# A change to a kernel

A Trainium2 kernel in Tile. Each change is traced through the code before it is run; then its result is given, and at the end why.

## The inputs

From the reference program:

~~~python
kernel_name = 'mk_gnn_ffn_d1_gnn_r16_0cce89'
~~~

The reference program's inputs, by name, type and shape:

~~~text
x: float32 [3125, 256]
src: int32 [103125]
dst: int32 [103125]
edge_weight1: float32 [103125, 1]
L0_gnn_mW1: float32 [513, 256]
L0_gnn_mb1: float32 [256]
L0_gnn_ln_g: float32 [256]
L0_gnn_ln_b: float32 [256]
L0_gnn_mW2: float32 [256, 256]
L0_gnn_mb2: float32 [256]
L0_gnn_uW1: float32 [512, 256]
L0_gnn_ub1: float32 [256]
L0_gnn_uW2: float32 [256, 256]
L0_gnn_ub2: float32 [256]
L0_ffn_attention_mask: float32 [8, 1, 1, 256]
L0_ffn_wr: float32 [256, 1]
L0_ffn_br: float32 [1]
L0_ffn_w1: float32 [256, 1024]
L0_ffn_b1: float32 [1024]
L0_ffn_w2: float32 [1024, 256]
L0_ffn_b2: float32 [256]
~~~

## The kernel

This version passes the check below.

~~~python
from contextlib import ExitStack
import concourse.bass as bass
import concourse.tile as tile
from concourse import mybir
from concourse._compat import with_exitstack
F32 = mybir.dt.float32
F16 = mybir.dt.float16
I16 = mybir.dt.int16
I32 = mybir.dt.int32
AF = mybir.ActivationFunctionType
ALU = mybir.AluOpType
PSUM = bass.MemoryType.PSUM
DRAM = bass.MemoryType.DRAM
N, D, E = 3125, 256, 103125
EPS = 1e-5
KK = 1561
NBN, NB = 62, 51
CAP = 17
BT = [CAP] * 50 + [8]
TILES = [(k, t) for k in range(NB) for t in range(BT[k])]
NT = len(TILES)
LN, EC = 125, 825
SC, NS = 30, 28
ROUNDS = [(0, 14), (14, 28)]
RUN, JR = 4, 1024
CAPR = CAP * 128 // RUN
MAINR = NT * 128 // RUN
SPILLR = NS * JR
DUMP = MAINR + SPILLR
NROWS = DUMP + NS * JR
MAGIC = 12582912.0
DOFF = 1562
class Kit:
    pass
def rsqrt_steps(nc, v, u, r):
    V = nc.vector
    c = 1 - 2.2e-4
    return [
        lambda: V.tensor_scalar(u.bitcast(I32), v.bitcast(I32), 0.5, float(0x1FBB4F2E - 2 * (1 << 23)),
                                op0=ALU.mult, op1=ALU.add),
        lambda: V.reciprocal(r, u),
        lambda: V.scalar_tensor_tensor(r, v, c / 16, r, op0=ALU.mult, op1=ALU.mult),
        lambda: V.scalar_tensor_tensor(u, u, c, r, op0=ALU.mult, op1=ALU.add),
        lambda: V.reciprocal(r, u),
        lambda: V.scalar_tensor_tensor(r, v, 4.0 / 16, r, op0=ALU.mult, op1=ALU.mult),
        lambda: V.tensor_add(u, u, r),
        lambda: V.reciprocal(r, u),
    ]
def rsqrt(nc, pool, v, P, n, nm):
    u = pool.tile([P, n], F32, name=nm + "u")
    r = pool.tile([P, n], F32, name=nm + "r")
    for f in rsqrt_steps(nc, v, u, r):
        f()
    return r
def iota(nc, t, pattern, base, cm):
    nc.gpsimd.iota(t, pattern=pattern, base=base, channel_multiplier=cm, allow_small_or_imprecise_dtypes=True)
def constants(tc, g, cp):
    nc = tc.nc
    V = nc.vector
    ia = cp.tile([128, 128], I32, name="ia")
    nc.gpsimd.iota(ia, pattern=[[1, 128]], base=0, channel_multiplier=-1)
    g.ia = ia
    g.idf = cp.tile([128, 128], F32, name="idf")
    V.tensor_scalar(g.idf, ia, 0.0, None, op0=ALU.is_equal)
    g.idh = cp.tile([128, 128], F16, name="idh")
    V.tensor_copy(g.idh, g.idf)
    g.iota1 = cp.tile([128, 64], F16, name="iota1")
    iota(nc, g.iota1, [[1, 64]], 1, 0)
    V.memset(g.iota1[:, NBN:], -1.0)
    pr = cp.tile([128, 2], F32, name="pr")
    iota(nc, pr[:, 0:1], [[0, 1]], 1, 1)
    g.pid = cp.tile([128, 1], F32, name="pid")
    V.tensor_scalar(pr[:, 1:2], pr[:, 0:1], 64.5, -64.0, op0=ALU.is_gt, op1=ALU.mult)
    V.tensor_add(pr[:, 0:1], pr[:, 0:1], pr[:, 1:2])
    V.tensor_scalar(pr[:, 1:2], pr[:, 0:1], NBN + 0.5, -100.0, op0=ALU.is_gt, op1=ALU.mult)
    V.tensor_add(g.pid, pr[:, 0:1], pr[:, 1:2])
def w2_prep(tc, g, cp, mW2, mb2, ln_g, ln_b):
    nc = tc.nc
    V = nc.vector
    with tc.tile_pool(name="w2p", bufs=1) as p, tc.tile_pool(name="w2ps", bufs=1, space=PSUM) as ps:
        w = p.tile([128, 2, 256], F32, name="w2w")
        nc.sync.dma_start(w, mW2.rearrange("(c p) n -> p c n", p=128))
        gb = p.tile([128, 2, 2], F32, name="w2g")
        nc.scalar.dma_start(gb[:, :, 0], ln_g.rearrange("(c p) -> p c", p=128))
        nc.scalar.dma_start(gb[:, :, 1], ln_b.rearrange("(c p) -> p c", p=128))
        b2 = p.tile([1, 256], F32, name="w2b")
        nc.scalar.dma_start(b2, mb2[None, :])
        d = p.tile([128, 2, 1], F32, name="w2l")
        V.tensor_sub(d, gb[:, :, 1:2], gb[:, :, 0:1])
        lb = p.tile([128, 2, 128], F32, name="w2lb")
        V.tensor_copy(lb, d.to_broadcast([128, 2, 128]))
        on = p.tile([1, 128], F32, name="w2on")
        V.memset(on, 1.0)
        u = ps.tile([128, 256], F32, name="w2u")
        for c in range(2):
            nc.tensor.matmul(u, lb[:, c, :], w[:, c, :], start=(c == 0), stop=False)
        nc.tensor.matmul(u, on, b2, start=False, stop=True)
        us = p.tile([128, 256], F32, name="w2us")
        V.tensor_scalar(us, u, 1.0 / 256, None, op0=ALU.mult)
        ws = p.tile([128, 2, 256], F32, name="w2s")
        for c in range(2):
            V.scalar_tensor_tensor(ws[:, c, :], w[:, c, :], gb[:, c, 0:1], us, op0=ALU.mult, op1=ALU.add)
        g.W2h = cp.tile([128, 2, 256], F16, name="W2h")
        g.W2l = cp.tile([128, 2, 256], F16, name="W2l")
        V.tensor_copy(g.W2h, ws)
        V.tensor_sub(g.W2l, ws, g.W2h)
def node_prologue(tc, g, cp, ex, x, mW1, mb1, ub2, Bd, xhd):
    nc = tc.nc
    V = nc.vector
    P = lambda n, b, **kw: ex.enter_context(tc.tile_pool(name=n, bufs=b, **kw))
    c1 = P("npc", 1)
    p = P("np", 2)
    ps = P("nps", 1, space=PSUM)
    W = c1.tile([128, 4, 256], F32, name="W1")
    nc.sync.dma_start(W, mW1[0:512].rearrange("(c p) n -> p c n", p=128))
    r2 = c1.tile([2, 256], F32, name="r2")
    nc.scalar.dma_start(r2[0:1], mb1[None, :])
    nc.scalar.dma_start(r2[1:2], mW1[512:513])
    ub = c1.tile([125, 256], F32, name="ub2")
    nc.scalar.dma_start(ub, bass.AP(tensor=ub2.tensor, offset=ub2.offset, ap=[[0, 125], [1, 256]]))
    ii = c1.tile([2, 64], I32, name="l2i")
    nc.gpsimd.iota(ii, pattern=[[1, 64]], base=0, channel_multiplier=-NBN)
    l2 = c1.tile([2, 64], F32, name="l2")
    la = c1.tile([2, 64], F32, name="l2a")
    V.tensor_scalar(l2, ii, 0.0, None, op0=ALU.is_ge)
    V.tensor_scalar(la, ii, float(NBN), None, op0=ALU.is_lt)
    V.tensor_mul(l2, l2, la)
    nid = c1.tile([128, 64], F16, name="nid")
    V.tensor_scalar(nid[64:128], g.ia[64:128, 64:128], 0.0, -1.0, op0=ALU.is_equal, op1=ALU.mult)
    def bin_rows(k):
        n = min(NBN, N - k * NBN)
        ap = ps.tile([128, 256], F32, name="apt")
        for o in (0, 64):
            nc.tensor.matmul(ap[o:o + 64], l2, r2, start=True, stop=True)
        for c in range(2):
            for o in (0, 64):
                nc.tensor.matmul(ap[o:o + n], g.hT[:, c, k * NBN:k * NBN + n], W[:, c, :], start=False, stop=True,
                                 skip_group_check=True)
        nc.scalar.copy(g.T[:, k, :], ap)
        nc.tensor.matmul(ap[64:128], nid[64:128], g.T[64:128, k, :], start=False, stop=True, skip_group_check=True)
        nc.scalar.copy(g.T[64:128, k, :], ap[64:128])
    k = 0
    for t in range(25):
        j = t % 3
        if j == 0:
            n = min(3, 25 - t)
            xa = p.tile([125, 3, 256], F32, name="xa", bufs=1)
            nc.sync.dma_start(xa[:, :n], x.rearrange("(t p) d -> p t d", p=125)[:, t:t + n])
            st = p.tile([125, 3, 2], F32, name="nst")
            v = p.tile([125, 3], F32, name="nv")
            nb = p.tile([125, 3], F32, name="nnb")
            for i in range(n):
                s6 = p.tile([125, 6], F32, name="s6")
                V.bn_stats(s6, xa[:, i])
                V.bn_aggr(st[:, i], s6)
            V.tensor_scalar(v[:, :n], st[:, :n, 1], EPS, None, op0=ALU.add)
            r = rsqrt(nc, p, v[:, :n], 125, n, "nr")
            V.scalar_tensor_tensor(nb[:, :n], st[:, :n, 0], -1.0, r, op0=ALU.mult, op1=ALU.mult)
        h = p.tile([125, 256], F32, name="h")
        nc.scalar.activation(h, xa[:, j], AF.Identity, bias=nb[:, j:j + 1], scale=r[:, j:j + 1])
        xh = p.tile([125, 256], F32, name="xh", bufs=1)
        nc.gpsimd.tensor_add(xh, h, xa[:, j])
        nc.gpsimd.tensor_add(xh, xh, ub)
        nc.sync.dma_start(xhd[t * 125:(t + 1) * 125], xh)
        tp = ps.tile([128, 2, 125], F32, name="tp")
        for c in range(2):
            nc.tensor.transpose(tp[:, c, :], h[:, c * 128:(c + 1) * 128], g.idf[:125, :125])
        nc.scalar.copy(g.hT[:, :, t * 125:(t + 1) * 125], tp)
        bp = ps.tile([125, 256], F32, name="bp")
        for c in range(2):
            nc.tensor.matmul(bp, g.hT[:, c, t * 125:(t + 1) * 125], W[:, 2 + c, :], start=(c == 0), stop=(c == 1))
        bs = p.tile([125, 256], F32, name="bs", bufs=1)
        nc.scalar.copy(bs, bp)
        nc.sync.dma_start(Bd[t * 125:(t + 1) * 125], bs)
        while k < NB and min((k + 1) * NBN, N) <= (t + 1) * 125:
            bin_rows(k)
            k += 1
class Sort:
    def __init__(self, tc, g, ex, src, dst, d2, table):
        self.tc, self.g, self.table = tc, g, table
        self.src = src.rearrange("(p c) -> p c", p=LN)
        self.dst = dst.rearrange("(p c) -> p c", p=LN)
        self.d2 = d2.rearrange("(p c) o -> p (c o)", p=LN)
        nc = tc.nc
        V = nc.vector
        P = lambda n, b, **kw: ex.enter_context(tc.tile_pool(name=n, bufs=b, **kw))
        self.c1 = c1 = P("so_c", 1)
        self.w = P("so_w", 1)
        self.oh = P("so_oh", 2)
        self.rc = P("so_rc", 2)
        self.pa = P("so_pa", 2, space=PSUM)
        self.pm = P("so_pm", 1, space=PSUM)
        zr = c1.tile([128, 384], I32, name="zr")
        nc.gpsimd.memset(zr, 0)
        tv = table[:DUMP].rearrange("r w -> (r w)")
        o, tot = 0, DUMP * 12 // 128
        while o < tot:
            m = 384 if tot - o >= 384 else tot - o
            n = min(4, (tot - o) // m)
            nc.sync.dma_start(tv[o * 128:(o + n * m) * 128].rearrange("(p n f) -> p n f", p=128, n=n),
                              zr[:, None, :m].to_broadcast([128, n, m]))
            o += n * m
        NB1 = NB + 1
        self.SL = c1.tile([128, 128], F16, name="SL")
        V.tensor_scalar(self.SL, g.ia, 0.0, None, op0=ALU.is_gt)
        self.U = c1.tile([128, 128], F32, name="U")
        V.tensor_copy(self.U, self.SL)
        self.nsh = c1.tile([128, 128], F32, name="nsh")
        V.tensor_scalar(self.nsh, g.ia, 1.0, -1.0, op0=ALU.is_equal, op1=ALU.mult)
        self.on = c1.tile([NB1, NB1], F32, name="on")
        V.memset(self.on, 1.0)
        self.ek = c1.tile([128, 2 * NB1], F16, name="ek")
        V.memset(self.ek, 0.0)
        V.memset(self.ek[:, NB1:NB1 + 1], 1.0)
        pi = c1.tile([128, NB], I32, name="pi")
        nc.gpsimd.iota(pi, pattern=[[-1, NB]], base=0, channel_multiplier=1)
        self.pat = c1.tile([128, NB], F16, name="pat")
        pt2 = c1.tile([128, NB], F16, name="pt2")
        V.tensor_scalar(self.pat, pi, 0.0, 64.0, op0=ALU.is_equal, op1=ALU.mult)
        V.tensor_scalar(pt2, pi, 64.0, None, op0=ALU.is_equal)
        V.tensor_add(self.pat, self.pat, pt2)
        self.iL = c1.tile([128, 128, SC], F16, name="iL")
        iota(nc, self.iL, [[1, 128], [0, SC]], 0, 0)
        self.iJ = c1.tile([116, JR], F16, name="iJ")
        iota(nc, self.iJ, [[1, JR]], 0, 0)
        self.jj = c1.tile([128, 8], F32, name="jj")
        iota(nc, self.jj, [[128, 8]], 0, 1)
        self.kb = c1.tile([NB1, NS], F32, name="kb")
        self.cap = c1.tile([NB1, NS], F32, name="cap")
        kd = c1.tile([NB1, NS], F32, name="kd")
        kp = c1.tile([NB1, NS], F32, name="kp")
        iota(nc, self.kb, [[0, NS]], 0, CAPR)
        iota(nc, kd, [[JR, NS]], DUMP, 0)
        iota(nc, kp, [[0, NS]], 0, 1)
        V.tensor_scalar(self.cap, kp, float(NB), None, op0=ALU.is_equal)
        V.tensor_sub(kd, kd, self.kb)
        V.tensor_mul(kd, kd, self.cap)
        V.tensor_add(self.kb, self.kb, kd)
        V.tensor_scalar(self.cap, kp, float(NB - 1), float((BT[NB - 1] - CAP) * 128 // RUN), op0=ALU.is_equal,
                        op1=ALU.mult)
        V.tensor_scalar(self.cap, self.cap, float(CAPR), None, op0=ALU.add)
        self.car = c1.tile([NB1, 2], F32, name="car")
        V.memset(self.car, 0.0)
    def prefix(self, x, n, nm):
        V = self.tc.nc.vector
        t = [self.w.tile([NB + 1, n], F32, name=nm + "%d" % i) for i in range(2)]
        d, i = 1, 0
        while d < n:
            y = t[i]
            V.tensor_copy(y[:, :d], x[:, :d])
            V.tensor_add(y[:, d:], x[:, d:], x[:, :n - d])
            x, d, i = y, 2 * d, 1 - i
        return x
    def round(self, s0, s1):
        tc, g, nc = self.tc, self.g, self.tc.nc
        V, w, pm = nc.vector, self.w, self.pm
        NB1 = NB + 1
        ns = s1 - s0
        C = ns * SC
        ec = min(EC, s1 * SC) - s0 * SC
        H = C // 2
        cs = slice(s0 * SC, s0 * SC + ec)
        srci = w.tile([LN, C], I32, name="srci")
        dsti = w.tile([LN, C], I32, name="dsti")
        d2f = w.tile([LN, C], F32, name="d2f")
        nc.sync.dma_start(srci[:, :ec], self.src[:, cs])
        nc.scalar.dma_start(dsti[:, :ec], self.dst[:, cs])
        nc.scalar.dma_start(d2f[:, :ec], self.d2[:, cs])
        bn = w.tile([LN, C], F16, name="bn")
        F = [w.tile([LN, C], F16, name="fld%d" % i) for i in range(4)]
        if ec < C:
            V.memset(bn[:, ec:], -1.0)
            for f in F:
                V.memset(f[:, ec:], 0.0)
        s1_ = w.tile([LN, C], F32, name="s1")
        t = w.tile([LN, C], F32, name="t")
        V.tensor_scalar(s1_[:, :ec], srci[:, :ec], 1.0, None, op0=ALU.add)
        V.tensor_scalar(t[:, :ec], s1_[:, :ec], 1.0 / NBN, (0.5 - 1.0) / NBN - 0.5, op0=ALU.mult, op1=ALU.add)
        V.tensor_scalar(t[:, :ec], t[:, :ec], MAGIC, MAGIC, op0=ALU.add, op1=ALU.subtract)
        V.tensor_copy(bn[:, :ec], t[:, :ec])
        V.scalar_tensor_tensor(F[2][:, :ec], t[:, :ec], -float(NBN), s1_[:, :ec], op0=ALU.mult, op1=ALU.add)
        V.tensor_scalar(F[3][:, :ec], dsti[:, :ec], -float(DOFF), None, op0=ALU.add)
        MK = w.tile([LN, NB, C], F16, name="MK")
        cnt = w.tile([NB1, ns, SC], F32, name="cnt")
        ct = self.pa.tile([NB1, 2, 512], F32, name="pa")
        for k in range(NB):
            V.tensor_scalar(MK[:, k], bn, float(k), None, op0=ALU.is_equal)
            for h in range(2):
                nc.tensor.matmul(ct[:, h, :H], self.ek[:LN, NB1 - k:2 * NB1 - k], MK[:, k, h * H:(h + 1) * H],
                                 start=(k == 0), stop=(k == NB - 1))
        V.tensor_copy(cnt.rearrange("k s c -> k (s c)").rearrange("k (h c) -> k h c", h=2), ct[:, :, :H])
        ab = [w.tile([NB1, ns, SC], F32, name="pf%d" % i) for i in range(2)]
        x, d, i = cnt, 1, 0
        while d < SC:
            y = ab[i]
            V.tensor_copy(y[:, :, :d], x[:, :, :d])
            V.tensor_add(y[:, :, d:], x[:, :, d:], x[:, :, :SC - d])
            x, d, i = y, 2 * d, 1 - i
        inc, exc = x, ab[i]
        S = lambda nm: w.tile([NB1, ns], F32, name=nm)
        r = S("r")
        V.tensor_scalar(r, inc[:, :, SC - 1], 1.0 / RUN, (RUN - 1.0) / RUN - 0.375, op0=ALU.mult, op1=ALU.add)
        V.tensor_scalar(r, r, MAGIC, MAGIC, op0=ALU.add, op1=ALU.subtract)
        V.tensor_sub(exc, inc, cnt)
        sp = pm.tile([NB1, 4, ns], F32, name="sp")
        nc.tensor.matmul(sp[:, 0], self.U[:NB1, :NB1], r, start=True, stop=True)
        ro = S("ro")
        V.tensor_copy(ro, sp[:, 0])
        V.scalar_tensor_tensor(exc, ro[:, :, None].to_broadcast([NB1, ns, SC]), float(RUN), exc, op0=ALU.mult,
                               op1=ALU.add)
        ST = w.tile([128, C], F16, name="ST")
        V.memset(ST, 0.0)
        exf = exc.rearrange("k s c -> k (s c)")
        q = inc.rearrange("k s c -> k (s c)")
        V.tensor_scalar(q, exf, 1.0 / 64, 0.5 / 64 - 0.5, op0=ALU.mult, op1=ALU.add)
        V.tensor_scalar(q, q, MAGIC, MAGIC, op0=ALU.add, op1=ALU.subtract)
        V.tensor_copy(ST[:NB], q[:NB])
        V.scalar_tensor_tensor(ST[64:64 + NB], q[:NB], -64.0, exf[:NB], op0=ALU.mult, op1=ALU.add)
        m = s1_
        V.memset(m, float(RUN * JR))
        for k in range(NB):
            R = self.pa.tile([LN, 2, 512], F32, name="pa")
            for h in range(2):
                nc.tensor.matmul(R[:, h, :H], self.SL[:LN, :LN], MK[:, k, h * H:(h + 1) * H], start=True, stop=False)
                nc.tensor.matmul(R[:, h, :H], self.pat[:115, k:k + 1].to_broadcast([115, LN]),
                                 ST[:115, h * H:(h + 1) * H], start=False, stop=True)
            V.copy_predicated(m.rearrange("p (h c) -> p h c", h=2),
                              MK[:, k].rearrange("p (h c) -> p h c", h=2).bitcast(I16), R[:, :, :H])
        pre = S("pre")
        inr = self.prefix(r, ns, "pr")
        V.tensor_sub(pre, inr, r)
        V.tensor_scalar(pre, pre, self.car[:, 0:1], None, op0=ALU.add)
        V.tensor_add(self.car[:, 0:1], self.car[:, 0:1], inr[:, ns - 1:ns])
        room = S("room")
        V.tensor_sub(room, self.cap[:, s0:s1], pre)
        V.tensor_scalar(room, room, 0.0, None, op0=ALU.max)
        V.tensor_tensor(room, room, r, op=ALU.min)
        sr = S("sr")
        V.tensor_sub(sr, r, room)
        ins = self.prefix(sr, ns, "sq")
        nc.tensor.matmul(sp[:, 1, 0:1], self.U[:NB1, :NB1], ins[:, ns - 1:ns], start=True, stop=True)
        nc.tensor.matmul(sp[:, 2, 0:1], self.on, ins[:, ns - 1:ns], start=True, stop=True)
        l1, l2 = S("l1"), S("l2_")
        brk = w.tile([116, ns], F32, name="brk")
        V.memset(brk, 1.0e6)
        V.tensor_copy(brk[:NB1], ro)
        V.tensor_add(l1, self.kb[:, s0:s1], pre)
        V.tensor_sub(l1, l1, ro)
        V.tensor_add(room, ro, room)
        V.tensor_copy(brk[64:64 + NB], room[:NB])
        V.tensor_sub(l2, ins, sr)
        V.tensor_scalar(l2, l2, sp[:, 1, 0:1], float(MAINR), op0=ALU.add, op1=ALU.add)
        V.tensor_scalar(l2, l2, self.car[:, 1:2], None, op0=ALU.add)
        V.tensor_sub(l2, l2, room)
        V.tensor_add(self.car[:, 1:2], self.car[:, 1:2], sp[:, 2, 0:1])
        nc.tensor.matmul(sp[:, 3], g.idf[:NB1, :NB1], l1, start=True, stop=False)
        nc.tensor.matmul(sp[:, 3], self.nsh[:NB1, :NB1], l2, start=False, stop=True)
        dd = w.tile([116, ns], F32, name="dd")
        V.memset(dd, 0.0)
        V.tensor_copy(dd[:NB1], sp[:, 3])
        V.tensor_sub(dd[64:64 + NB], l2[:NB], l1[:NB])
        DD = w.tile([116, ns, 3], F16, name="DD")
        dh = w.tile([116, ns], F32, name="dh")
        V.tensor_scalar(dh, dd, 1.0 / 128, MAGIC, op0=ALU.mult, op1=ALU.add)
        V.tensor_scalar(dh, dh, MAGIC, None, op0=ALU.subtract)
        V.tensor_copy(DD[:, :, 0], dh)
        V.scalar_tensor_tensor(DD[:, :, 1], dh, -128.0, dd, op0=ALU.mult, op1=ALU.add)
        V.memset(DD[:, :, 2], 0.0)
        V.memset(DD[:NB1, :, 2], 1.0)
        nc.scalar.copy(F[0][:, :ec], d2f[:, :ec])
        V.tensor_sub(F[1][:, :ec], d2f[:, :ec], F[0][:, :ec])
        mi, ti = srci, dsti
        lo = w.tile([LN, C], F16, name="lo")
        co = w.tile([LN, C], F16, name="co")
        V.tensor_copy(mi, m)
        V.tensor_scalar(ti, mi, 2, 127, op0=ALU.logical_shift_right, op1=ALU.bitwise_and)
        V.tensor_copy(lo, ti)
        V.tensor_scalar(ti, mi, 9, 2, op0=ALU.logical_shift_right, op1=ALU.logical_shift_left)
        V.tensor_scalar(mi, mi, 3, None, op0=ALU.bitwise_and)
        V.tensor_add(co, ti, mi)
        for s in range(ns):
            sl = slice(s * SC, (s + 1) * SC)
            LO = self.oh.tile([LN, 128, SC], F16, name="LO")
            CO = self.oh.tile([LN, 32, SC], F16, name="CO")
            VV = self.oh.tile([LN, 4, 32, SC], F16, name="VV")
            V.tensor_tensor(LO, self.iL[:LN], lo[:, None, sl].to_broadcast([LN, 128, SC]), op=ALU.is_equal)
            V.tensor_tensor(CO, self.iL[:LN, :32], co[:, None, sl].to_broadcast([LN, 32, SC]), op=ALU.is_equal)
            for i in range(4):
                V.tensor_tensor(VV[:, i], CO, F[i][:, None, sl].to_broadcast([LN, 32, SC]), op=ALU.mult)
            cm = self.rc.tile([116, JR], F16, name="cm")
            V.tensor_scalar(cm, self.iJ, brk[:, s:s + 1], None, op0=ALU.is_ge)
            pp = self.pa.tile([128, 2, 512], F32, name="pa")
            ps = pp[:, 0, :128].rearrange("p (f c) -> p f c", f=4)
            for c in range(SC):
                nc.tensor.matmul(ps, LO[:, :, c], VV[:, :, :, c], start=(c == 0), stop=(c == SC - 1))
            pd = pp[:, 1, :24].rearrange("p (h w) -> p h w", h=8)
            for h in range(8):
                nc.tensor.matmul(pd[:, h], cm[:, h * 128:(h + 1) * 128], DD[:, s, :], start=True, stop=True)
            rec = self.rc.tile([128, 32, 3], I32, name="rec")
            rh = rec.bitcast(F16)
            V.tensor_scalar(rec[:, :, 0], ps[:, 3], float(DOFF), None, op0=ALU.add)
            nc.scalar.copy(rh[:, :, 2:5], ps[:, 0:3].rearrange("p f c -> p c f"))
            nc.scalar.activation(rh.rearrange("p (h i) w -> p h i w", i=RUN)[:, :, :, 5],
                                 pd[:, :, 2:3].to_broadcast([128, 8, RUN]), AF.Copy, bias=-1.0)
            dx = self.rc.tile([128, 8], F32, name="dx")
            di = self.rc.tile([128, 8], I32, name="di")
            V.scalar_tensor_tensor(dx, pd[:, :, 0], 128.0, self.jj, op0=ALU.mult, op1=ALU.add)
            V.tensor_add(di, dx, pd[:, :, 1])
            for h in range(8):
                i = nc.gpsimd.indirect_dma_start(
                    out=self.table, out_offset=bass.IndirectOffsetOnAxis(ap=di[:, h:h + 1], axis=0),
                    in_=rec[:, RUN * h:RUN * h + RUN].rearrange("p i w -> p (i w)"), in_offset=None)
                if s0 + s or h:
                    tc.declare_no_dep(i.ins, group="scatter", reason="distinct rows")
                tc.add_to_no_dep_group("scatter", i.ins)
class Pipe:
    L0, L1, LO = 13, 10, 20
    def __init__(self, tc, g, ex, table, Bd, aT, planes):
        self.tc, self.nc, self.g, self.Bd, self.aT = tc, tc.nc, g, Bd, aT
        self.NP = (NT + 1) // 2
        self.NG = (self.NP + 3) // 4
        P = lambda n, b, **kw: ex.enter_context(tc.tile_pool(name=n, bufs=b, **kw))
        self.po = P("ml_o", 3)
        self.ps = P("ml_s", 5)
        self.p = P("ml_p", 3)
        self.pst = P("ml_st", 3)
        self.pp = P("ps_pre", 1, space=PSUM)
        self.pz = P("ps_zt", 2, space=PSUM)
        self.py = P("ps_y", 2, space=PSUM)
        self.pa = P("ps_a", 2, space=PSUM)
        self.pt = P("ps_t", 1, space=PSUM)
        self.R = P("ml_r", 1).tile([128, NT, 3], I32, name="Rall")
        self.RH = self.R.bitcast(F16)
        self.rec = table[:MAINR].rearrange("r (i w) -> (r i) w", w=3)
        self.planes = planes
        self.G, self.Q, self.rsq, self.AG = {}, {}, [], {}
    def load(self):
        nc = self.nc
        for k in range(NB):
            t0, n = k * CAP, BT[k]
            e = (nc.sync, nc.scalar)[k % 2]
            e.dma_start(self.R[:, t0:t0 + n], self.rec[t0 * 128:(t0 + n) * 128].rearrange("(p t) w -> p t w", p=128))
        for t0 in range(0, NT, 128):
            n = min(128, NT - t0)
            tp = self.pt.tile([128, 3, 128], F16, name="tp")
            for i, f in enumerate((4, 2, 3)):
                nc.tensor.transpose(tp[:n, i], self.RH[:, t0:t0 + n, f], self.g.idh)
            pl = self.po.tile([128, 3, 128], F16, name="pl")
            nc.scalar.copy(pl[:n], tp[:n])
            nc.sync.dma_start(self.planes[:, t0 * 128:(t0 + n) * 128].rearrange("f (t p) -> t f p", p=128), pl[:n])
    def tiles(self, q):
        return list(range(2 * q, min(2 * q + 2, NT)))
    def gt(self, y):
        return list(range(8 * y, min(8 * y + 8, NT)))
    def X(self, y):
        nc = self.nc
        n, a = len(self.gt(y)), 8 * y
        d = self.G[y] = {}
        x = d["x"] = self.po.tile([128, 1024], F16, name="x")
        pl = self.planes[0:1, a * 128:(a + n) * 128]
        nc.sync.dma_start(x[:, :n * 128], bass.AP(tensor=pl.tensor, offset=pl.offset, ap=[[0, 128], [1, n * 128]]))
    def oh_ops(self, y):
        nc, g = self.nc, self.g
        n, a = len(self.gt(y)), 8 * y
        d = self.G[y]
        ot = d["ot"] = self.po.tile([128, 1024], F16, name="ot")
        of = d["of"] = self.po.tile([128, 8, 64], F32, name="of", bufs=7)
        d["s"] = self.ps.tile([128, 8, 256], F32, name="s")
        d["st"] = self.pst.tile([128, 4, 2, 3], F32, name="st")
        pl = self.planes[1:3, a * 128:(a + n) * 128]
        def onehot_t():
            nc.vector.tensor_scalar(ot[:, :n * 128], d["x"][:, :n * 128], g.pid, None, op0=ALU.is_equal)
            nc.sync.dma_start(ot[62:64, :n * 128], pl)
            nc.sync.dma_start(ot[126:128, :n * 128], pl)
        def onehot(h):
            m = slice(h * (n // 2), n if h else n // 2)
            k = m.stop - m.start
            if k:
                nc.vector.tensor_tensor(of[:, m], g.iota1[:, None, :].to_broadcast([128, k, 64]),
                                        self.RH[:, a + m.start:a + m.stop, 4:5].to_broadcast([128, k, 64]),
                                        op=ALU.is_equal)
        return [onehot_t, lambda: onehot(0), lambda: onehot(1)]
    def pre(self, q):
        nc, d, ts = self.nc, self.G[q // 4], self.tiles(q)
        j0 = 2 * (q % 4)
        pre = self.pp.tile([128, 2, 256], F32, name="pre")
        for j, t in enumerate(ts):
            nc.tensor.matmul(pre[:, j], d["ot"][:, (j0 + j) * 128:(j0 + j + 1) * 128], self.g.T[:, TILES[t][0], :],
                             start=True, stop=True)
        self.Q[q] = dict(pre=pre)
    def gather(self, q):
        nc, d, ts = self.nc, self.G[q // 4], self.tiles(q)
        J, j0, s = len(ts), 2 * (q % 4), d["s"]
        nc.scalar.copy(s[:, j0:j0 + J], self.Q[q]["pre"][:, :J])
        for j, t in enumerate(ts):
            nc.gpsimd.indirect_dma_start(out=s[:, j0 + j], out_offset=None, in_=self.Bd,
                                         in_offset=bass.IndirectOffsetOnAxis(ap=self.R[:, t, 0:1], axis=0),
                                         compute_op=ALU.add)
    def silu1(self, q):
        j0 = 2 * (q % 4)
        sj = self.G[q // 4]["s"][:, j0:j0 + len(self.tiles(q))]
        self.nc.scalar.activation(sj, sj, AF.Silu)
    def stats(self, q):
        V, d, J, j0 = self.nc.vector, self.G[q // 4], len(self.tiles(q)), 2 * (q % 4)
        st = d["st"]
        assert J == 2
        V.bn_stats(st[:, j0 // 2].rearrange("p a b -> p (a b)"), d["s"][:, j0:j0 + 2].rearrange("p t f -> p f t"))
    def rs_ops(self, y):
        V, d, n = self.nc.vector, self.G[y], len(self.gt(y))
        stf = d["st"].rearrange("p a b c -> p (a b) c")
        mean, m2 = stf[:, :n, 1], stf[:, :n, 2]
        v, u, r, nb = (self.pst.tile([128, 8], F32, name=c)[:, :n] for c in ("v", "u", "r", "nb"))
        d["r"], d["nb"] = r, nb
        return [lambda: V.tensor_scalar(v, m2, 1.0 / 256, EPS, op0=ALU.mult, op1=ALU.add)] + \
            rsqrt_steps(self.nc, v, u, r) + \
            [lambda: V.scalar_tensor_tensor(nb, mean, -1.0, r, op0=ALU.mult, op1=ALU.mult),
             lambda: V.tensor_scalar(nb, nb, 1.0, None, op0=ALU.add)]
    def pop(self, n):
        for _ in range(min(n, len(self.rsq))):
            self.rsq.pop(0)()
    def norm(self, q):
        V, d, j0 = self.nc.vector, self.G[q // 4], 2 * (q % 4)
        z = self.Q[q]["z"] = self.p.tile([128, 2, 256], F32, name="z")
        for j in range(len(self.tiles(q))):
            i = j0 + j
            V.tensor_scalar(z[:, j], d["s"][:, i], d["r"][:, i:i + 1], d["nb"][:, i:i + 1], op0=ALU.mult, op1=ALU.add)
    def trans(self, q):
        e = self.Q[q]
        zt = e["zt"] = self.pz.tile([128, 2, 2, 128], F32, name="zt")
        for j in range(len(self.tiles(q))):
            for c in range(2):
                self.nc.tensor.transpose(zt[:, j, c], e["z"][:, j, c * 128:(c + 1) * 128], self.g.idf)
    def high(self, q):
        e, J = self.Q[q], len(self.tiles(q))
        e["zh"] = self.p.tile([128, 2, 2, 128], F16, name="zh")
        self.nc.scalar.copy(e["zh"][:, :J], e["zt"][:, :J])
    def low(self, q):
        e, J = self.Q[q], len(self.tiles(q))
        e["zl"] = self.p.tile([128, 2, 2, 128], F16, name="zl")
        self.nc.vector.tensor_sub(e["zl"][:, :J], e["zt"][:, :J], e["zh"][:, :J])
    def mm2(self, q):
        nc, e, g = self.nc, self.Q[q], self.g
        y = e["y"] = self.py.tile([128, 2, 256], F32, name="y")
        for j in range(len(self.tiles(q))):
            for c in range(2):
                nc.tensor.matmul(y[:, j], e["zh"][:, j, c], g.W2h[:, c], start=(c == 0), stop=False)
                nc.tensor.matmul(y[:, j], e["zh"][:, j, c], g.W2l[:, c], start=False, stop=False)
            for c in range(2):
                nc.tensor.matmul(y[:, j], e["zl"][:, j, c], g.W2h[:, c], start=False, stop=(c == 1))
    def silu2(self, q):
        e, J = self.Q[q], len(self.tiles(q))
        e["m"] = self.p.tile([128, 2, 256], F32, name="m")
        self.nc.scalar.activation(e["m"][:, :J], e["y"][:, :J], AF.Silu)
    def aggr(self, q):
        nc, e, d, j0 = self.nc, self.Q.pop(q), self.G[q // 4], 2 * (q % 4)
        done = []
        for j, t in enumerate(self.tiles(q)):
            k, tt = TILES[t]
            if tt == 0:
                self.AG[k] = self.pa.tile([128, 256], F32, name="ag")
            o = (tt % 2) * 64
            nc.tensor.matmul(self.AG[k][o:o + 64], d["of"][:, j0 + j, :], e["m"][:, j], start=(tt < 2),
                             stop=(tt >= BT[k] - 2))
            if tt == BT[k] - 1:
                done.append(k)
        return done
    def out1(self, k):
        self.ags = self.p.tile([128, 256], F32, name="ags", bufs=2)
        self.nc.scalar.copy(self.ags, self.AG.pop(k))
    def out2(self, k):
        self.tp = self.pt.tile([128, 2, 128], F32, name="tp")
        for c in range(2):
            self.nc.tensor.transpose(self.tp[:, c], self.ags[:, c * 128:(c + 1) * 128], self.g.idf)
    def out3(self, k):
        n = min(NBN, N - k * NBN)
        o = self.aT[:, :, k * NBN:k * NBN + n]
        self.nc.vector.tensor_copy(o, self.tp[:, :, 0:n])
        self.nc.vector.tensor_add(o, o, self.tp[:, :, 64:64 + n])
    def run(self):
        ok = lambda q: 0 <= q < self.NP
        ohq, outq = [], []
        def do(f, q):
            if ok(q):
                return f(q)
        L0, L1 = self.L0, self.L1
        for q in range(-self.LO, self.NP + 6):
            y, ph = divmod(q + self.LO, 4)
            if ph == 0 and y < self.NG:
                self.X(y)
            do(self.trans, q + 2)
            done = do(self.aggr, q - 2) or []
            do(self.mm2, q)
            do(self.pre, q + L0)
            nxt = []
            for st, k in outq:
                if st == 1:
                    self.out2(k)
                    nxt.append((2, k))
            do(self.gather, q + L0 - 1)
            do(self.silu2, q - 1)
            do(self.high, q + 2)
            do(self.silu1, q + L1)
            for st, k in outq:
                if st == 0:
                    self.out1(k)
                    nxt.append((1, k))
            self.pop(1)
            do(self.low, q + 1)
            self.pop(2)
            for st, k in outq:
                if st == 2:
                    self.out3(k)
            outq = nxt + [(0, k) for k in done]
            if ph == 1 and 0 <= y - 1 < self.NG:
                ohq = self.oh_ops(y - 1)
            if ohq:
                ohq.pop(0)()
            do(self.norm, q + 3)
            self.pop(1)
            p = q + L1 - 1
            if ok(p):
                self.stats(p)
                if p % 4 == 3 or p == self.NP - 1:
                    self.rsq += self.rs_ops(p // 4)
        assert not outq and not self.rsq and not ohq
def spill(tc, g, nrows, table, Td, Bd, aT, mW1):
    nc = tc.nc
    V = nc.vector
    with tc.tile_pool(name="sp0", bufs=1) as p0:
        nf = p0.tile([1, 1], F32, name="nf")
        ni = p0.tile([1, 1], I32, name="ni")
        V.tensor_scalar(nf, nrows, RUN / 128.0, 0.5 - RUN / 256.0, op0=ALU.mult, op1=ALU.add)
        V.tensor_scalar(nf, nf, MAGIC, MAGIC, op0=ALU.add, op1=ALU.subtract)
        V.tensor_copy(ni, nf)
        n = nc.values_load(ni, min_val=0, max_val=SPILLR * RUN // 128)
        with tc.If(n > 0), ExitStack() as ex:
            P = lambda nm, b, **kw: ex.enter_context(tc.tile_pool(name=nm, bufs=b, **kw))
            c1, p, ps = P("sp_c", 1), P("sp_p", 1), P("sp_ps", 1, space=PSUM)
            nc.sync.dma_start(Td.rearrange("p k d -> p (k d)"), g.T.rearrange("p k d -> p (k d)"))
            wd = c1.tile([128, 256], F32, name="wd")
            wr = mW1[512:513]
            nc.sync.dma_start(wd, bass.AP(tensor=wr.tensor, offset=wr.offset, ap=[[0, 128], [1, 256]]))
            io = c1.tile([128, N], F32, name="io")
            iota(nc, io, [[1, N]], 0, 0)
            Tr = Td.rearrange("p k d -> (p k) d")
            rec = table[MAINR:DUMP].rearrange("r (i w) -> (r i) w", w=3)
            with tc.For_i(0, n, 1) as i:
                R = p.tile([128, 3], I32, name="R")
                nc.sync.dma_start(R, rec[bass.ds(i * 128, 128)])
                RH = R.bitcast(F16)
                f = p.tile([128, 8], F32, name="f")
                V.tensor_copy(f[:, 0:4], RH[:, 2:6])
                V.tensor_scalar(f[:, 4:5], f[:, 2:3], 0.5, None, op0=ALU.is_gt)
                V.scalar_tensor_tensor(f[:, 5:6], f[:, 3:4], float(NBN), f[:, 2:3], op0=ALU.mult, op1=ALU.add)
                V.tensor_mul(f[:, 5:6], f[:, 5:6], f[:, 4:5])
                V.tensor_scalar(f[:, 5:6], f[:, 5:6], -1.0, None, op0=ALU.add)
                V.tensor_scalar(f[:, 6:7], f[:, 2:3], 1.0, -1.0, op0=ALU.max, op1=ALU.add)
                V.scalar_tensor_tensor(f[:, 6:7], f[:, 6:7], float(NB), f[:, 3:4], op0=ALU.mult, op1=ALU.add)
                V.tensor_scalar(f[:, 7:8], f[:, 6:7], 64.0 * NB, None, op0=ALU.add)
                ri = p.tile([128, 2], I32, name="ri")
                V.tensor_copy(ri, f[:, 6:8])
                V.tensor_add(f[:, 0:1], f[:, 0:1], f[:, 1:2])
                gh = p.tile([128, 2, 256], F16, name="gh")
                gb = p.tile([128, 256], F32, name="gb")
                off = bass.IndirectOffsetOnAxis
                for h in range(2):
                    nc.gpsimd.indirect_dma_start(out=gh[:, h], out_offset=None, in_=Tr, in_offset=off(ap=ri[:, h:h + 1], axis=0))
                nc.gpsimd.indirect_dma_start(out=gb, out_offset=None, in_=Bd, in_offset=off(ap=R[:, 0:1], axis=0))
                s = p.tile([128, 256], F32, name="s")
                V.tensor_add(s, gb, gh[:, 0])
                V.tensor_add(s, s, gh[:, 1])
                V.scalar_tensor_tensor(s, wd, f[:, 0:1], s, op0=ALU.mult, op1=ALU.add)
                nc.scalar.activation(s, s, AF.Silu)
                st = p.tile([128, 6], F32, name="st")
                mv = p.tile([128, 2], F32, name="mv")
                v = p.tile([128, 1], F32, name="v")
                V.bn_stats(st, s)
                V.bn_aggr(mv, st)
                V.tensor_scalar(v, mv[:, 1:2], EPS, None, op0=ALU.add)
                r = rsqrt(nc, p, v, 128, 1, "sr")
                z = p.tile([128, 256], F32, name="z")
                V.tensor_scalar(z, s, mv[:, 0:1], r, op0=ALU.subtract, op1=ALU.mult)
                V.tensor_scalar(z, z, 1.0, None, op0=ALU.add)
                zt = ps.tile([128, 2, 128], F32, name="zt")
                for c in range(2):
                    nc.tensor.transpose(zt[:, c], z[:, c * 128:(c + 1) * 128], g.idf)
                zh = p.tile([128, 2, 128], F16, name="zh")
                zl = p.tile([128, 2, 128], F16, name="zl")
                V.tensor_copy(zh, zt)
                V.tensor_sub(zl, zt, zh)
                y = ps.tile([128, 256], F32, name="y")
                for j, (a, b) in enumerate(((zh, g.W2h), (zh, g.W2l), (zl, g.W2h))):
                    for c in range(2):
                        nc.tensor.matmul(y, a[:, c], b[:, c], start=(j + c == 0), stop=(j + c == 3))
                m = p.tile([128, 256], F32, name="m")
                nc.scalar.activation(m, y, AF.Silu)
                oh = p.tile([128, N], F32, name="oh")
                V.tensor_scalar(oh, io, f[:, 5:6], None, op0=ALU.is_equal)
                for c in range(2):
                    for o in range(0, N, 500):
                        k = min(500, N - o)
                        pa = ps.tile([128, 500], F32, name="pa", bufs=2)
                        nc.tensor.matmul(pa[:, :k], m[:, c * 128:(c + 1) * 128], oh[:, o:o + k], start=True, stop=True)
                        V.tensor_add(aT[:, c, o:o + k], aT[:, c, o:o + k], pa[:, :k])
def split16(nc, pool, src, shape, nm):
    hi = pool.tile(shape, F16, name=nm + "h")
    lo = pool.tile(shape, F16, name=nm + "l")
    nc.vector.tensor_copy(hi, src)
    nc.vector.tensor_sub(lo, src, hi)
    return hi, lo
def node_epilogue(tc, g, aT, exh, xhd, out, uW1, ub1, uW2, wr, br, w1, b1, w2, b2):
    nc = tc.nc
    V = nc.vector
    blocks = [(b * 4, 4) for b in range(6)] + [(24, 1)]
    with ExitStack() as ex:
        P = lambda n, b, **kw: ex.enter_context(tc.tile_pool(name=n, bufs=b, **kw))
        c1 = P("ep_c", 1)
        xn16 = [c1.tile([128, 2, N], F16, name="xnT%d" % i) for i in range(2)]
        base = c1.tile([125, 25, 256], F32, name="base")
        wt = c1.tile([125, 25], F32, name="wt")
        W1 = c1.tile([128, 4, 256], F32, name="uW1")
        nc.sync.dma_start(W1, uW1.rearrange("(c p) n -> p c n", p=128))
        W2 = c1.tile([128, 2, 256], F32, name="uW2")
        nc.sync.dma_start(W2, uW2.rearrange("(c p) n -> p c n", p=128))
        ub = c1.tile([128, 2], F32, name="ub")
        nc.sync.dma_start(ub, ub1.rearrange("(c p) -> p c", p=128))
        wrb = c1.tile([125, 256], F32, name="wrb")
        nc.sync.dma_start(wrb, bass.AP(tensor=wr.tensor, offset=wr.offset, ap=[[0, 125], [1, 256]]))
        brb = c1.tile([125, 1], F32, name="brb")
        nc.sync.dma_start(brb, bass.AP(tensor=br.tensor, offset=br.offset, ap=[[0, 125], [1, 1]]))
        fb1 = c1.tile([128, 8], F32, name="fb1")
        nc.sync.dma_start(fb1, b1.rearrange("(c p) -> p c", p=128))
        with tc.tile_pool(name="ep_w", bufs=1) as pw:
            t = pw.tile([128, 2, 1024], F32, name="fw1")
            nc.sync.dma_start(t, w1.rearrange("(c p) n -> p c n", p=128))
            F1h, F1l = split16(nc, c1, t, [128, 2, 1024], "F1")
            t = pw.tile([128, 8, 256], F32, name="fw2")
            nc.sync.dma_start(t, w2.rearrange("(c p) n -> p c n", p=128))
            F2h, F2l = split16(nc, c1, t, [128, 8, 256], "F2")
            t = pw.tile([1, 256], F32, name="fb2")
            nc.sync.dma_start(t, b2[None, :])
            B2h, B2l = split16(nc, c1, t, [1, 256], "B2")
        one = c1.tile([1, 128], F16, name="one")
        V.memset(one, 1.0)
        before = c1.tile([125, 125], F32, name="before")
        V.tensor_scalar(before, g.ia[:125, :125], 0.0, None, op0=ALU.is_lt)
        pst, pp = P("ep_st", 2), P("ep_ps", 1, space=PSUM)
        p = exh.enter_context(tc.tile_pool(name="ep_p", bufs=2, side="right"))
        for bt, nt in blocks:
            n0, n = bt * 125, nt * 125
            y1 = p.tile([128, 2, 500], F32, name="y1")
            for oc in range(2):
                u = pp.tile([128, 500], F32, name="u", bufs=2)
                for kc in range(4):
                    rhs = (g.hT if kc < 2 else aT)[:, kc % 2, n0:n0 + n]
                    nc.tensor.matmul(u[:, :n], W1[:, kc, oc * 128:(oc + 1) * 128], rhs, start=(kc == 0), stop=(kc == 3))
                nc.scalar.activation(y1[:, oc, :n], u[:, :n], AF.Silu, bias=ub[:, oc:oc + 1])
            xh = p.tile([125, 4, 256], F32, name="xh")
            nc.sync.dma_start(xh[:, :nt], xhd[n0:n0 + n].rearrange("(t p) d -> p t d", p=125))
            st = pst.tile([125, 4, 2], F32, name="st")
            for j in range(nt):
                ps = pp.tile([125, 256], F32, name="o2", bufs=2)
                for c in range(2):
                    nc.tensor.matmul(ps, y1[:, c, j * 125:(j + 1) * 125], W2[:, c], start=(c == 0), stop=(c == 1))
                V.tensor_add(xh[:, j], ps, xh[:, j])
                s6 = pst.tile([125, 6], F32, name="s6")
                V.bn_stats(s6, xh[:, j])
                V.bn_aggr(st[:, j], s6)
            v = pst.tile([125, 4], F32, name="v")
            V.tensor_scalar(v[:, :nt], st[:, :nt, 1], EPS, None, op0=ALU.add)
            r = rsqrt(nc, pst, v[:, :nt], 125, nt, "er")
            for j in range(nt):
                t = bt + j
                xn = p.tile([125, 256], F32, name="xn")
                V.tensor_scalar(xn, xh[:, j], st[:, j, 0:1], r[:, j:j + 1], op0=ALU.subtract, op1=ALU.mult)
                nc.gpsimd.tensor_add(base[:, t], xh[:, j], xn)
                sc = p.tile([125, 256], F32, name="sc")
                V.scalar_tensor_tensor(sc, xn, 1.0, wrb, op0=ALU.mult, op1=ALU.mult, accum_out=wt[:, t:t + 1])
                tp = pp.tile([128, 2, 125], F32, name="tp", bufs=2)
                for c in range(2):
                    nc.tensor.transpose(tp[:, c], xn[:, c * 128:(c + 1) * 128], g.idf[:125, :125])
                sl = slice(t * 125, (t + 1) * 125)
                nc.scalar.copy(xn16[0][:, :, sl], tp)
                V.tensor_sub(xn16[1][:, :, sl], tp, xn16[0][:, :, sl])
        V.tensor_scalar(wt, wt, brb, None, op0=ALU.add)
        wrow = c1.tile([125, 25, 125], F32, name="wrow")
        for t0 in range(0, 25, 4):
            n = min(4, 25 - t0)
            tp = pp.tile([125, 4, 125], F32, name="tp", bufs=2)
            for j in range(n):
                nc.tensor.transpose(tp[:, j], wt[:, t0 + j:t0 + j + 1].to_broadcast([125, 125]), g.idf[:125, :125])
            nc.scalar.copy(wrow[:, t0:t0 + n], tp[:, :n])
        rk = c1.tile([125, 3, 25], F32, name="rk")
        V.memset(rk, 0.0)
        scr = c1.tile([125, 25, 125], F16, name="scr")
        cw = c1.tile([125, 25], F32, name="cw")
        def rank(t):
            s = wt[:, t:t + 1]
            if t:
                V.tensor_scalar(scr[:, :t], wrow[:, :t], s, None, op0=ALU.is_ge, op1=ALU.add, accum_out=rk[:, 0, t:t + 1])
            V.tensor_scalar(scr[:, t:], wrow[:, t:], s, None, op0=ALU.is_gt, op1=ALU.add, accum_out=rk[:, 1, t:t + 1])
            V.scalar_tensor_tensor(scr[:, t], wrow[:, t], s, before, op0=ALU.is_equal, op1=ALU.mult,
                                   accum_out=rk[:, 2, t:t + 1])
            c = cw[:, t:t + 1]
            V.tensor_add(c, rk[:, 0, t:t + 1], rk[:, 1, t:t + 1])
            V.tensor_add(c, c, rk[:, 2, t:t + 1])
            V.scalar_tensor_tensor(c, c, float(KK), s, op0=ALU.is_lt, op1=ALU.mult)
        exh.close()
        p = P("ep_q", 2)
        for bt, nt in blocks:
            n0, n = bt * 125, nt * 125
            hh = p.tile([128, 8, 500], F16, name="hh")
            hl = p.tile([128, 8, 500], F16, name="hl")
            for oc in range(8):
                u = pp.tile([128, 500], F32, name="u", bufs=2)
                i = 0
                for c in range(2):
                    for a, b in ((F1h, 0), (F1h, 1), (F1l, 0)):
                        nc.tensor.matmul(u[:, :n], a[:, c, oc * 128:(oc + 1) * 128], xn16[b][:, c, n0:n0 + n],
                                         start=(i == 0), stop=(i == 5))
                        i += 1
                hf = p.tile([128, 500], F32, name="hf")
                nc.scalar.activation(hf[:, :n], u[:, :n], AF.Gelu_apprx_tanh, bias=fb1[:, oc:oc + 1])
                V.tensor_copy(hh[:, oc, :n], hf[:, :n])
                V.tensor_sub(hl[:, oc, :n], hf[:, :n], hh[:, oc, :n])
            for j in range(nt):
                rank(bt + j)
            for j in range(nt):
                t = bt + j
                sl = slice(j * 125, (j + 1) * 125)
                ps = pp.tile([125, 256], F32, name="o2", bufs=2)
                nc.tensor.matmul(ps, one[:, :125], B2h, start=True, stop=False)
                nc.tensor.matmul(ps, one[:, :125], B2l, start=False, stop=False)
                for oc in range(8):
                    nc.tensor.matmul(ps, hh[:, oc, sl], F2h[:, oc], start=False, stop=False)
                    nc.tensor.matmul(ps, hh[:, oc, sl], F2l[:, oc], start=False, stop=False)
                    nc.tensor.matmul(ps, hl[:, oc, sl], F2h[:, oc], start=False, stop=(oc == 7))
                ot = p.tile([125, 256], F32, name="ot", bufs=3)
                V.scalar_tensor_tensor(ot, ps, cw[:, t:t + 1], base[:, t], op0=ALU.mult, op1=ALU.add)
                nc.sync.dma_start(out[t * 125:(t + 1) * 125], ot)
@with_exitstack
def gnn_ffn_kernel(ctx, tc, x, src, dst, edge_weight1, mW1, mb1, ln_g, ln_b, mW2, mb2, uW1, ub1, uW2, ub2,
                   wr, br, w1, b1, w2, b2, out):
    nc = tc.nc
    g = Kit()
    cp = ctx.enter_context(tc.tile_pool(name="cp", bufs=1))
    dr = ctx.enter_context(tc.tile_pool(name="dr", bufs=1, space=DRAM))
    table = dr.tile([NROWS, 12], I32, name="table")
    Bd = dr.tile([N, 256], F32, name="Bd")
    xhd = dr.tile([N, 256], F32, name="xhd")
    Td = dr.tile([128, NB, 256], F16, name="Td")
    planes = dr.tile([3, NT * 128], F16, name="planes")
    exh, ext = ExitStack(), ExitStack()
    g.hT = exh.enter_context(tc.tile_pool(name="pht", bufs=1, side="right")).tile([128, 2, N], F32, name="hT")
    g.T = ext.enter_context(tc.tile_pool(name="ptt", bufs=1, side="right")).tile([128, NB, 256], F16, name="T")
    constants(tc, g, cp)
    w2_prep(tc, g, cp, mW2, mb2, ln_g, ln_b)
    nsp = cp.tile([1, 1], F32, name="nsp")
    with ExitStack() as ex:
        so = Sort(tc, g, ex, src, dst, edge_weight1, table)
        with tc.high_priority():
            for s0, s1 in ROUNDS:
                so.round(s0, s1)
        node_prologue(tc, g, cp, ex, x, mW1, mb1, ub2, Bd, xhd)
        nc.vector.tensor_copy(nsp, so.car[0:1, 1:2])
    aT = cp.tile([128, 2, N], F32, name="aT")
    with ExitStack() as ex:
        pipe = Pipe(tc, g, ex, table, Bd, aT, planes)
        pipe.load()
        with tc.manual_schedule():
            pipe.run()
    spill(tc, g, nsp, table, Td, Bd, aT, mW1)
    ext.close()
    node_epilogue(tc, g, aT, exh, xhd, out, uW1, ub1, uW2, wr, br, w1, b1, w2, b2)
_INS = ["x", "src", "dst", "edge_weight1", "L0_gnn_mW1", "L0_gnn_mb1", "L0_gnn_ln_g", "L0_gnn_ln_b", "L0_gnn_mW2",
        "L0_gnn_mb2", "L0_gnn_uW1", "L0_gnn_ub1", "L0_gnn_uW2", "L0_gnn_ub2", "L0_ffn_wr", "L0_ffn_br", "L0_ffn_w1",
        "L0_ffn_b1", "L0_ffn_w2", "L0_ffn_b2"]
_OUTS = [((N, D), "float32")]
def kernel(**inputs):
    import numpy as _np
    import concourse.bacc as _bacc
    import concourse.tile as _tile
    from concourse import mybir as _mybir
    from concourse.bass_utils import run_bass_kernel_spmd as _run
    nc = _bacc.Bacc("TRN2", target_bir_lowering=False, num_devices=1)
    arrays, args = {}, []
    for name in _INS:
        a = _np.ascontiguousarray(inputs[name])
        arrays[f"in_{name}_dram"] = a
        args.append(nc.dram_tensor(f"in_{name}_dram", a.shape, _mybir.dt.from_np(a.dtype), kind="ExternalInput").ap())
    for i, (shape, dtype) in enumerate(_OUTS):
        dt = _mybir.dt.from_np(_np.dtype(dtype))
        args.append(nc.dram_tensor(f"out_{i}_dram", shape, dt, kind="ExternalOutput").ap())
    with _tile.TileContext(nc) as tc:
        gnn_ffn_kernel(tc, *args)
    r = _run(nc, [arrays], core_ids=[0])
    return r.results[0]["out_0_dram"]
~~~

## The check

Each version is built for the chip and then run in the instruction-level simulator with its race detector on. The run must end, and the outputs must be finite and agree with the reference within bounds. A version can fail by a data race, a semaphore race, a deadlock, NaN or inf, wrong values, a read of memory that it has not written, or a refusal by the build. The simulator fills memory that was never written with NaN and refuses most reads of bytes that still belong to an earlier tile. Tile gives a tile its slot at its first write; tiles of one tag take their slots in the order in which the code first writes them, while other ready work may be reordered; a deadlock over slots is found when the kernel is built.

## Change 1, to the kernel above

~~~diff
--- before.py
+++ after.py
@@ -414,18 +414,17 @@
                     tc.declare_no_dep(i.ins, group="scatter", reason="distinct rows")
                 tc.add_to_no_dep_group("scatter", i.ins)
 class Pipe:
-    L0, L1, LO = 13, 10, 20
+    L0, L1, LO = 18, 14, 26
     def __init__(self, tc, g, ex, table, Bd, aT, planes):
         self.tc, self.nc, self.g, self.Bd, self.aT = tc, tc.nc, g, Bd, aT
         self.NP = (NT + 1) // 2
         self.NG = (self.NP + 3) // 4
         P = lambda n, b, **kw: ex.enter_context(tc.tile_pool(name=n, bufs=b, **kw))
         self.po = P("ml_o", 3)
-        self.ps = P("ml_s", 5)
+        self.ps = P("ml_s", 6)
         self.p = P("ml_p", 3)
         self.pst = P("ml_st", 3)
-        self.pp = P("ps_pre", 1, space=PSUM)
-        self.pz = P("ps_zt", 2, space=PSUM)
+        self.pp = P("ps_pre", 2, space=PSUM)
         self.py = P("ps_y", 2, space=PSUM)
         self.pa = P("ps_a", 2, space=PSUM)
         self.pt = P("ps_t", 1, space=PSUM)
@@ -524,29 +523,34 @@
         for j in range(len(self.tiles(q))):
             i = j0 + j
             V.tensor_scalar(z[:, j], d["s"][:, i], d["r"][:, i:i + 1], d["nb"][:, i:i + 1], op0=ALU.mult, op1=ALU.add)
+    def high(self, q):
+        e = self.Q[q]
+        if q % 2 == 0:
+            self.hl = self.p.tile([128, 4, 2, 256], F16, name="hl")
+        e["hl"] = self.hl[:, 2 * (q % 2):2 * (q % 2) + 2]
+        self.nc.scalar.copy(e["hl"][:, :, 0], e["z"])
+    def low(self, q):
+        e = self.Q[q]
+        self.nc.vector.tensor_sub(e["hl"][:, :, 1], e["z"], e["hl"][:, :, 0])
     def trans(self, q):
-        e = self.Q[q]
-        zt = e["zt"] = self.pz.tile([128, 2, 2, 128], F32, name="zt")
-        for j in range(len(self.tiles(q))):
-            for c in range(2):
-                self.nc.tensor.transpose(zt[:, j, c], e["z"][:, j, c * 128:(c + 1) * 128], self.g.idf)
-    def high(self, q):
-        e, J = self.Q[q], len(self.tiles(q))
-        e["zh"] = self.p.tile([128, 2, 2, 128], F16, name="zh")
-        self.nc.scalar.copy(e["zh"][:, :J], e["zt"][:, :J])
-    def low(self, q):
-        e, J = self.Q[q], len(self.tiles(q))
-        e["zl"] = self.p.tile([128, 2, 2, 128], F16, name="zl")
-        self.nc.vector.tensor_sub(e["zl"][:, :J], e["zt"][:, :J], e["zh"][:, :J])
+        if q % 2 == 0 and q < self.NP - 1:
+            return
+        n = 2 * (q % 2) + 2
+        zt = self.p.tile([128, 4, 2, 2, 128], F16, name="zt")
+        self.nc.sync.dma_start_transpose(zt[:, :n].rearrange("p t h c e -> p (t h c) e"),
+                                         self.hl[:, :n].rearrange("p t h f -> p (t h f)"))
+        for i in range(n // 2):
+            self.Q[q - (n // 2 - 1) + i]["zt"] = zt[:, 2 * i:2 * i + 2]
     def mm2(self, q):
         nc, e, g = self.nc, self.Q[q], self.g
         y = e["y"] = self.py.tile([128, 2, 256], F32, name="y")
         for j in range(len(self.tiles(q))):
+            zt = e["zt"][:, j]
             for c in range(2):
-                nc.tensor.matmul(y[:, j], e["zh"][:, j, c], g.W2h[:, c], start=(c == 0), stop=False)
-                nc.tensor.matmul(y[:, j], e["zh"][:, j, c], g.W2l[:, c], start=False, stop=False)
+                nc.tensor.matmul(y[:, j], zt[:, 0, c], g.W2h[:, c], start=(c == 0), stop=False)
+                nc.tensor.matmul(y[:, j], zt[:, 0, c], g.W2l[:, c], start=False, stop=False)
             for c in range(2):
-                nc.tensor.matmul(y[:, j], e["zl"][:, j, c], g.W2h[:, c], start=False, stop=(c == 1))
+                nc.tensor.matmul(y[:, j], zt[:, 1, c], g.W2h[:, c], start=False, stop=(c == 1))
     def silu2(self, q):
         e, J = self.Q[q], len(self.tiles(q))
         e["m"] = self.p.tile([128, 2, 256], F32, name="m")
@@ -587,7 +591,6 @@
             y, ph = divmod(q + self.LO, 4)
             if ph == 0 and y < self.NG:
                 self.X(y)
-            do(self.trans, q + 2)
             done = do(self.aggr, q - 2) or []
             do(self.mm2, q)
             do(self.pre, q + L0)
@@ -598,14 +601,15 @@
                     nxt.append((2, k))
             do(self.gather, q + L0 - 1)
             do(self.silu2, q - 1)
-            do(self.high, q + 2)
+            do(self.high, q + 6)
             do(self.silu1, q + L1)
             for st, k in outq:
                 if st == 0:
                     self.out1(k)
                     nxt.append((1, k))
             self.pop(1)
-            do(self.low, q + 1)
+            do(self.low, q + 5)
+            do(self.trans, q + 5)
             self.pop(2)
             for st, k in outq:
                 if st == 2:
@@ -615,7 +619,7 @@
                 ohq = self.oh_ops(y - 1)
             if ohq:
                 ohq.pop(0)()
-            do(self.norm, q + 3)
+            do(self.norm, q + 7)
             self.pop(1)
             p = q + L1 - 1
             if ok(p):
~~~

### Trace

1. The diff, hunk by hunk.
 - Lags `L0, L1, LO` go from 13, 10, 20 to 18, 14, 26.
 - Pool `ml_s` goes from 5 to 6 buffers of `s`; `ps_pre` goes from 1 to 2; pool `ps_zt` is removed.
 - `high` and `low` now write fp16 halves of `z` into a tile `hl` [128, 4, 2, 256] shared by two q, held in `self.hl`.
 - `trans` becomes one DMA transpose per pair, from `self.hl` to an SBUF tile `zt` in `ml_p`.
 - `mm2` reads `zt` halves as its stationary operand.
 - In `run`, the early `trans` at q+2 goes. `high` moves to q+6, `low` to q+5, `trans` to q+5 after `low`, and `norm` to q+7.

2. Sizes. NT = 50·17 + 8 = 858, so NP = 429, NG = 108, and every q has two tiles. The last q is 428, which is even and alone in its pair; the last group, 107, has n = 2.

3. Do the new lags break the one-hot stages? For group y, `X` is traced at 4y−26, `oh_ops` at 4y−21, and its three operations at 4y−21, 4y−20 and 4y−19. `pre(4y)` is at 4y−18, after the first write of `ot`. `of` is read last by `aggr(4y+3)` at 4y+5, and its seventh successor is first written at 4y+8. `ot` is read last at 4y−15 and its third successor is written at 4y−9. These close.

4. Do the statistics reach `norm` in time? `stats(4y+3)` is at 4y+3−13 = 4y−10, and eleven operations are queued there. Four are popped at 4y−9, four at 4y−8, and three before `norm` at 4y−7, which is exactly `norm(4y)`. At the tail, `stats(427)` is at 414 and `stats(428)` at 415; `norm(424)` at 417 again has 4+4+3, and `norm(428)` at 421 has all 22 operations. The margin is zero but sufficient.

5. Slots of `s`: group y is first written by the copy in `gather(4y)` at 4y−17 and last read by `norm(4y+3)` at 4y−4. Its successor with 6 buffers starts at 4y+7. `st` starts at 4y−13 and its third successor at 4y−1, after the last rsqrt operation at 4y−7. No wait cycle arises there.

6. PSUM: `pre` 2, `y` 2, `ag` 2 and `tp` 1 give 7 banks of 8. Each tile is at most 2 KiB.

7. SBUF during the pipe, per partition, padded to 32 bytes.
 - `cp` with `aT`: 3552 + 25024 = 28576. `hT` 25024, `T` 26112, `Rall` 10304.
 - `ml_o`: 2304 + 6144 + 6144 + 14336 = 28928. `ml_s`: 6·8192 = 49152.
 - `ml_p`: `z` 6144, `hl` 12288, `zt` 12288, `m` 6144, `ags` 2048, together 38912. `ml_st`: 672.
 - The sum is 207680, against about 208 KiB (the Trainium skill's page on SBUF gives 224 KiB less 16 KiB of descriptor scratch). It fits.

8. Is the DMA transpose legal? It is issued from `nc.sync`, moves fp16, has 128 partitions and writes SBUF. The Trainium skill's page on DMA asks for an HWDGE issuer, a 2-byte dtype, a partition count that is a multiple of 16 and an SBUF destination; these hold. The input is [128, 2048], the output [128, 16, 128]. Block (t, h, c) holds columns t·512 + h·256 + c·128 onward, so `zt[:, j][:, 0, c]` is the transposed high half and index 1 the low half. All transposes share one queue. Legal as to operands.

9. Does `mm2` find its `zt`? For the pair (e, e+1), `trans(e+1)` is traced at iteration e−4 and sets both `self.Q[...]["zt"]`; `mm2(e)` is at iteration e. For 428, n = 2 and the entry is its own. The third successor of a `zt` tile is written after the last `mm2` of the tile. The names exist in time.

10. Which tile does `trans` read? `high` runs `if q % 2 == 0: self.hl = self.p.tile(...)`, and `trans` reads `self.hl[:, :n]`, not `e["hl"]`. In one iteration the order is `do(self.high, q + 6)`, then `do(self.low, q + 5)`, then `do(self.trans, q + 5)`.
 - Iteration −6: `high(0)` makes tile A and writes A[:, 0:2, 0].
 - Iteration −5: `high(1)` writes A[:, 2:4, 0]; `low(0)` writes A[:, 0:2, 1]; `trans(0)` returns.
 - Iteration −4: `high(2)` makes tile B, sets `self.hl` to B and writes B[:, 0:2, 0]. `low(1)` uses its stored `e["hl"]` and completes A. `trans(1)` has n = 4 and reads `self.hl[:, :4]`, which is now B.

11. What of B is written when `trans(1)` reads it? Only B[:, 0:2, 0]. `low(2)` writes B[:, 0:2, 1] at iteration −3, `high(3)` writes B[:, 2:4, 0] at −3, and `low(3)` writes B[:, 2:4, 1] at −2. All three are traced after the transpose, so they become later writers rather than producers. The transpose reads 3 of the 4 parts, 3072 of 4096 bytes per partition, with no writer in this tile. B takes a fresh slot there; those bytes are either never written or left from an earlier phase's tile.

12. Does this hold later? At a middle trip, iteration 100, `high(106)` replaces `self.hl` and `trans(105)` reads the new tile; every odd `trans` up to 427 does so, since q+6 is even exactly when q+5 is odd. Only `trans(428)` at iteration 423 is right, as `high(429)` is skipped. From the fourth tile on, the unwritten parts lie in a reused slot, still holding an older `hl` tile's data.

13. Could another fault come first? Slots, banks and operands closed in steps 3 to 9, and no cycle of waits was found. Dependency tracking would order the later writes behind the transpose, so no race is expected. Had the stale bytes been allowed through, the result would be NaN or wrong messages. The read itself comes first, on every schedule: the forecast is that the run stops at the first pair's transpose, which reads parts of an `hl` tile that nobody has yet written.

Verdict before the run: it reads memory that it has not written, or goes out of bounds (chance of passing: 3 in 100).

### Result

The version read memory that it had not written, or went out of bounds.

~~~text
RuntimeError: Attempt to read data for sbuf tensor hl_5206 (id: 510) accessed memory that's potentially conflicting with
  - CO_3486 (line 384, id: 289)
  - LO_3567 (line 383, id: 295)
  - CO_3568 (line 384, id: 296)
~~~

## Trying a fix

Step 10 found it: `hl_5206` is the tile `trans` takes through the replaced `self.hl`. The `CO` (line 384) and `LO` (line 383) tiles named are the sort's, whose bytes lie under its unwritten parts. Each q must carry its own pair's tile.

~~~diff
--- before.py
+++ after.py
@@ -528,4 +528,5 @@
         if q % 2 == 0:
             self.hl = self.p.tile([128, 4, 2, 256], F16, name="hl")
+        e["pair"] = self.hl
         e["hl"] = self.hl[:, 2 * (q % 2):2 * (q % 2) + 2]
         self.nc.scalar.copy(e["hl"][:, :, 0], e["z"])
@@ -539,5 +540,5 @@
         zt = self.p.tile([128, 4, 2, 2, 128], F16, name="zt")
         self.nc.sync.dma_start_transpose(zt[:, :n].rearrange("p t h c e -> p (t h c) e"),
-                                         self.hl[:, :n].rearrange("p t h f -> p (t h f)"))
+                                         self.Q[q]["pair"][:, :n].rearrange("p t h f -> p (t h f)"))
         for i in range(n // 2):
             self.Q[q - (n // 2 - 1) + i]["zt"] = zt[:, 2 * i:2 * i + 2]
~~~

`trans(1)` now reads tile A, whose four parts are written by `high(0)`, `high(1)`, `low(0)` and `low(1)`, all traced earlier. `trans(428)` reads the two tiles of its own half. No bytes or banks are added, and three `hl` buffers suffice: the fourth tile is first written at iteration 0, after A's read at −4. What remains open is the block order of the DMA transpose, which the first fault hid; a wrong order would give wrong values. Chance of passing: 86 in 100.

The patched version passed the check.

The patched version passed, though it was not run on a chip. The patch cures the fault: each transpose reads the pair's own tile, so Tile orders it behind the writers of that tile, and no buffer and no hand-written wait is added. Nothing of the change is given up. Matching values also settle the block order that the forecast left open. Both hunks ran together and work only as a pair. The failing message did not print the reading instruction, but the pass bears out that it was the transpose.

## Why change 1 failed

The rule comes from the check as described: a version can fail by a read of memory that it has not written, and most reads of bytes that still belong to an earlier tile are refused. A tile that is complete in program order does not help a reader that names another one. The passing kernel had no `self.hl`; its `trans` read `e["z"]`, stored per q. By the code a chip would be harmed (not run): nearly every transpose would feed `mm2` the wrong tile.

The trace in hindsight. The forecast was right. Step 10 decided it, by setting `self.hl` in `trans` against the stored `e["hl"]` in `low` and ordering the three calls. Step 11's count, 3072 of 4096 bytes unwritten, recounts correctly.

Step 11 left open whether the bytes were "never written or left from an earlier phase's tile"; the message shows the second for at least some of them. The pass of the patched version agrees with steps 8 and 9 on the operands of the transpose and on where `mm2` finds its `zt`. Step 13's order of the later writes behind the transpose was not tested by either run. The trace named no second fault, and none showed.

To carry over. When a change shares one tile between pipelined stages through an attribute, list, in call order within one iteration, which stage rebinds it and which later stage still means the older tile; such a stage can either be called before the rebinding, with the older tile complete by then, or take its tile from a reference stored per index.
